# A change to a kernel

A Trainium2 kernel in raw Bass. Each change is traced through the code before it is run; then its result is given, and at the end why.

## The inputs

From the reference program:

~~~python
kernel_name = 'mk_gnn_preln_d2_gnn_r32_d9e01e'
~~~

The reference program's inputs, by name, type and shape:

~~~text
x: float32 [3125, 64]
src: int32 [103125]
dst: int32 [103125]
edge_attr_16: float32 [103125, 16]
edge_type_8: int32 [103125]
edge_weight1: float32 [103125, 1]
L0_gnn_weight: float32 [8, 64, 64]
L0_gnn_h_bias: float32 [64]
L0_gnn_loop_weight: float32 [64, 64]
L1_gnn_weights: float32 [5, 64, 128]
L1_gnn_biases: float32 [5, 64]
L1_gnn_edge_ws: float32 [5, 128, 16]
L1_gnn_edge_bs: float32 [5, 128]
L1_gnn_atts: float32 [5, 2, 128]
~~~

## The kernel

This version passes the check below. Parts that the changes do not touch are left out, as marked.

~~~python
from contextlib import ExitStack, contextmanager
import concourse.bass as bass
from concourse import mybir
ALU = mybir.AluOpType
ACT = mybir.ActivationFunctionType
AX = mybir.AxisListType.X
F32 = mybir.dt.float32
BF16 = mybir.dt.bfloat16
I32 = mybir.dt.int32
U16 = mybir.dt.uint16
P = 128
N, D = 3125, 64
NB = (N + P - 1) // P
NPAD = NB * P
NFULL = N // P
NREST = N - NFULL * P
E = 103125
R = 8
EF = 16
LAYERS, HEADS = 5, 2
NEG_SLOPE = 0.2
LN_EPS = 1e-5
BIG = 1e30
TE, KE = 125, 11
GE = E // (TE * KE)
BUF3 = 3
assert GE * TE * KE == E and GE % BUF3 == 0
G = 8
NG = 104
NT = NG * G
SL = NT * P
GS = G * P
assert NT >= (E + (P - 1) * NB) // P + 1
TURN = 26
NIT = NG // TURN
assert NIT * TURN == NG
NRB = G
TURNS = 4
W_PAY = EF + 4
UNITS = W_PAY // TURNS
ACC = 100
PER_BANK = 5
BANK = 512
NBANK = NB // PER_BANK
EA1 = EF + 1
LOOP = D + HEADS * EA1
XC = HEADS * D + 2 * HEADS
LB = 8
LH = LB // 2
PER_LAYER = 216
FILL_ROWS = SL // P // 16
SB = (NB + 3) // 4
HB = ((NB + 7) // 8, (NB + 3) // 8)
TC = (NT + P - 1) // P
CHUNKS = [(c, min(P, NT - c * P)) for c in range(TC)]
NODE_BATCHES = [(b, min(4, NB - b)) for b in range(0, NB, 4)]
class Order:
    def __init__(self, eng, sem):
        self.eng, self.sem, self.base, self.n = eng, sem, 0, 0
    def step(self, ins):
        self.n += 1
        ins.then_inc(self.sem, 1)
    def settle(self):
        self.eng.wait_ge(self.sem, self.base + self.n)
    def link(self, ins):
        self.step(ins)
        self.settle()
    @contextmanager
    def loop(self, count, per):
        base, n = self.base, self.n
        with self.eng.Fori(0, count) as i:
            self.base, self.n = base + n + i * per, 0
            yield i
            assert self.n == per, (self.n, per)
        self.base, self.n = base, n + count * per
def build_gnn(nc, x, src, dst, edge_attr_16, edge_type_8, edge_weight1, L0_gnn_weight, L0_gnn_h_bias,
              L0_gnn_loop_weight, L1_gnn_weights, L1_gnn_biases, L1_gnn_edge_ws, L1_gnn_edge_bs, L1_gnn_atts, out):
    def dram(name, shape, dt=F32):
        return nc.dram_tensor(name, shape, dt, kind="Internal").ap()
    rows_dram = dram("rows_dram", [GE, 2, TE * KE], U16)
    slots = dram("slots", [SL, W_PAY])
    fill_dram = dram("fill_dram", [SL + NPAD, 4])
    ea_dram = dram("ea_dram", [P, NT * EF])
    ce_dram = dram("ce_dram", [LAYERS, P, HEADS * NT])
    lohot_dram = dram("lohot_dram", [NG, P, GS], BF16)
# ... lines 86 to 89 left out
    with ExitStack() as ctx:
        def sb(name, shape, dt=F32, where=ctx):
            return where.enter_context(nc.sbuf_tensor(name, shape, dt))
        def sem(name):
            return ctx.enter_context(nc.semaphore(name))
        ps = ctx.enter_context(nc.psum_tensor("ps", [P, 8, BANK], F32))
        ident = sb("ident", [P, P])
        iota_row = sb("iota_row", [P, P])
        iota_col = sb("iota_col", [P, 1])
        ones = sb("ones", [P, P])
        zeros = sb("zeros", [P, BANK])
        gate = sb("gate", [P, 1], I32)
        gate2 = sb("gate2", [P, 1])
        gate_act = sb("gate_act", [P, 2])
        x_res = sb("x_res", [P, NB, D])
        h_sb = sb("h_sb", [P, NB, D])
        start_row = sb("start_row", [P, NB], I32)
        rel = sb("rel", [P, NT])
        idx = sb("idx", [P, NT + TURN * G], I32)
        tile_off = sb("tile_off", [1, NT], I32)
        lone = sb("lone", [P, NB])
        tile0 = sb("tile0", [P, NB])
        mean = sb("mean", [P, NB])
        var = sb("var", [P, NB])
        w_ext = sb("w_ext", [D, LAYERS, XC])
        edge_w = sb("edge_w", [HEADS * EA1, LAYERS, D])
        bias_out = sb("bias_out", [P, LAYERS, D])
        att_bias = sb("att_bias", [P, LAYERS, HEADS])
        with ExitStack() as prep:
            rows16 = sb("rows16", [GE, 2, KE * TE], U16, prep)
            edge_c = sb("edge_c", [TE, 6, GE, KE], F32, prep)
            lo_hot = sb("lo_hot", [TE, BUF3, KE, P], BF16, prep)
            hi_hot = sb("hi_hot", [TE, BUF3, KE, NB], BF16, prep)
            payload = sb("payload", [TE, BUF3, KE * W_PAY], F32, prep)
            snap = sb("snap", [P, BUF3, KE + 1, NB], F32, prep)
            picked = sb("picked", [TE, KE, NB], F32, prep)
            base_at = sb("base_at", [TE, KE], F32, prep)
            pos = sb("pos", [TE, BUF3, KE], I32, prep)
            hist = sb("hist", [P, NB], F32, prep)
            before = sb("before", [P, P], F32, prep)
            tiles_i = sb("tiles_i", [P, NB], I32, prep)
            tiles_f = sb("tiles_f", [P, NB], F32, prep)
            tiles_cum = sb("tiles_cum", [P, NB], F32, prep)
            first = sb("first", [P, NB], F32, prep)
            spare_row = sb("spare_row", [P, NB], F32, prep)
            before16 = sb("before16", [P, P], BF16, prep)
            ones16 = sb("ones16", [P, 1], BF16, prep)
            zeros16 = sb("zeros16", [P, BANK], BF16, prep)
            empty_slots = sb("empty_slots", [P, 4, W_PAY], F32, prep)
            empty_fill = sb("empty_fill", [P, FILL_ROWS, 4], F32, prep)
            w_types = sb("w_types", [D, R * D], F32, prep)
            w_loop = sb("w_loop", [D, D], F32, prep)
            bias_types = sb("bias_types", [P, D], F32, prep)
            tab0_sb = sb("tab0_sb", [P, R * D], F32, prep)
            hT = sb("hT", [D, NPAD], F32, prep)
            hT_block = sb("hT_block", [D, P], F32, prep)
            centred0 = sb("centred0", [P, NB, D], F32, prep)
            with ExitStack() as stage:
                edge_i = sb("edge_i", [GE, 3, KE * TE], I32, stage)
                edge_t = sb("edge_t", [GE, 6, KE, TE], F32, stage)
                part_i = sb("part_i", [GE, 2, KE * TE], I32, stage)
            with ExitStack() as stage:
                row_in = sb("row_in", [P, BUF3, 2, KE * TE], U16, stage)
# ... lines 153 to 155 left out
        ring = sb("ring", [P, TURN * G * P])
# ... lines 157 to 162 left out
        off_f = rest[0:1, 2 * NT:4 * NT].rearrange("p (a t) -> p a t", a=2)
        ea_pack = rest[:, 4 * NT:4 * NT + 2 * NG * EF].rearrange("p (q c) -> p q c", q=2)
        ce_size, onehot_size, sums_size = LAYERS * HEADS * NT, 2 * G * P, 2 * G * D
        ce_sb = left_over[:, 0:ce_size].rearrange("p (c t) -> p c t", t=NT)
# ... lines 167 to 169 left out
        centred = left_over[:, ce_size + onehot_size + sums_size:][:, 0:NB * D].rearrange("p (b d) -> p b d", d=D)
# ... lines 171 to 241 left out
        x_in = sem("x_in")
# ... lines 243 to 261 left out
        ea_out = [sem(f"ea_out{q}") for q in range(2)]
# ... lines 263 to 268 left out
        h_ready = sem("h_ready")
        loop_done = sem("loop_done")
        acc_read = sem("acc_read")
        back_packed = sem("back_packed")
# ... lines 273 to 278 left out
        tab0_out = sem("tab0_out")
        tab0_staged = sem("tab0_staged")
        off_ready = sem("off_ready")
        var_ready = sem("var_ready")
        std_ready = sem("std_ready")
# ... lines 284 to 349 left out
        def by_tile(line):
            whole = (NT // P) * P * P
            return (line[0:whole].rearrange("(c t e) -> t c e", t=P, e=P),
                    line[whole:SL].rearrange("(t e) -> t e", e=P))
        def bank(b, rows, cols, start=0):
            return ps[0:rows, b, start:start + cols]
        def acc_all(c0, c1):
            return ps[:, 0:NBANK, 0:PER_BANK * ACC].rearrange("p k (b c) -> p k b c", c=ACC)[:, :, :, c0:c1]
        @block.gpsimd
        def _(pool):
# ... lines 360 to 371 left out
            nc.gpsimd.memset(empty_slots[:], 0.0)
            nc.gpsimd.memset(x_res[:, NFULL, :], 0.0).then_inc(consts_ready, 1)
            pool.wait_ge(init_out, 32)
            def arrived(semaphore, value):
                pool.wait_ge(semaphore, value)
                order.settle()
                order.step(nc.gpsimd.tensor_tensor(gate[:], gate[:], gate[:], ALU.add))
            with order.loop(GE // BUF3, BUF3) as i:
                for q in range(BUF3):
                    arrived(pos_ready, i * BUF3 + q + 1)
                    for k in range(KE):
                        pool.indirect_dma_start(
                            slots, bass.IndirectOffsetOnAxis(ap=pos[:, q, k:k + 1], axis=0),
                            payload[:, q, k * W_PAY:(k + 1) * W_PAY], None).then_inc(scat[q], 16)
            pool.wait_ge(prep_over, 1)
            nc.gpsimd.iota(iota_tile[:], [[1, G], [G, NG]], base=0, channel_multiplier=0,
                           allow_small_or_imprecise_dtypes=True).then_inc(tiles_iota, 1)
            def gather(table, ring_rows, it):
                for j in range(TURN):
                    arrived(staged, it * TURN + j + 1)
                    for t in range(j * G, (j + 1) * G):
                        pool.indirect_dma_start(
                            ring_rows[:, t, :], None, table,
                            bass.IndirectOffsetOnAxis(ap=idx_stage[:, t:t + 1], axis=0),
                        ).then_inc(gathered[j], 16)
            pool.wait_ge(tab0_out, 16 * (NB + 1))
            with order.loop(NIT, TURN) as i:
                gather(tab0_rows, ring0, i)
            with order.loop(LAYERS, 2 + NG) as l:
                arrived(fill_ready, l + 1)
                for b in range(NB):
                    pool.indirect_dma_start(
                        fill_dram, bass.IndirectOffsetOnAxis(ap=start_row[:, b:b + 1], axis=0),
                        node_terms[:, b, :], None).then_inc(fill_out, 16)
                arrived(tab1_out, l * 16 + 16)
                with order.loop(NIT, TURN) as i:
                    gather(tab1, ring_rows, (l + 1) * NIT + i)
        @block.sync
        def _(sp):
            sp.dma_start(edge_i[:, 0, :], dst.rearrange("(g k) -> g k", g=GE)).then_inc(edges_in, 16)
            sp.dma_start(edge_i[:, 1, :], src.rearrange("(g k) -> g k", g=GE)).then_inc(edges_in, 16)
            sp.dma_start(edge_i[:, 2, :], edge_type_8.rearrange("(g k) -> g k", g=GE)).then_inc(edges_in, 16)
            sp.dma_start(edge_t[:, 0, :, :].rearrange("g k e -> g (k e)"),
                         edge_weight1.rearrange("(g k) o -> g (k o)", g=GE)).then_inc(edges_in, 16)
            sp.wait_ge(consts_ready, 1)
            sp.dma_start(x_res[:, 0:NFULL, :], nodes_in[0]).then_inc(x_in, 16)
            sp.dma_start(x_res[0:NREST, NFULL, :], nodes_in[1]).then_inc(x_in, 16)
            sp.dma_start(w_types[:].rearrange("i (r o) -> i r o", r=R),
                         L0_gnn_weight.rearrange("r i o -> i r o")).then_inc(w0_in, 16)
# ... lines 421 to 423 left out
            sp.dma_start(slots.rearrange("(p r c) w -> p r (c w)", p=P, c=4),
                         empty_slots[:].rearrange("p c w -> p (c w)").unsqueeze(1)
                         .to_broadcast([P, SL // (4 * P), 4 * W_PAY])).then_inc(init_out, 16)
            sp.dma_start(fill_dram[0:SL].rearrange("(p a r) c -> p a (r c)", p=P, r=FILL_ROWS),
                         empty_fill[:].rearrange("p r c -> p (r c)").unsqueeze(1)
                         .to_broadcast([P, SL // P // FILL_ROWS, FILL_ROWS * 4])).then_inc(init_out, 16)
            sp.wait_ge(edge_rows_ready, 2)
            sp.dma_start(rows_dram.rearrange("g a k -> g (a k)"),
                         rows16[:].rearrange("g a k -> g (a k)")).then_inc(rows_out, 16)
            sp.wait_ge(rows_out, 16)
            sp.wait_ge(edge_turn_used, KE)
            rows_flat = rows_dram.rearrange("g a k -> (g a k)")
            with sp.Fori(0, GE // BUF3) as i:
                for q in range(BUF3):
                    sp.wait_ge(payload_free, i * BUF3 + q + 1)
                    sp.dma_start(row_in[:, q, :, :].rearrange("p a k -> p (a k)"),
                                 rows_flat[bass.ds((i * BUF3 + q) * (2 * KE * TE), 2 * KE * TE)]
                                 .partition_broadcast(P)).then_inc(rows_in[q], 16)
                    sp.dma_start(payload[:, q, :].rearrange("e (k w) -> e k w", w=W_PAY)[:, :, 0:EF],
                                 edge_attr_16.rearrange("(g k e) f -> g e k f", k=KE, e=TE)
                                 [bass.ds(i * BUF3 + q, 1)].rearrange("o e k f -> (o e) k f")
                                 ).then_inc(rows_in[q], 16)
            sp.wait_ge(prep_over, 1)
            with sp.Fori(0, NRB // 2) as i:
                for q in range(2):
                    sp.wait_ge(back_packed, (i * 2 + q + 1) * UNITS)
                    sp.dma_start(back[:, q, :],
                                 slots_by_row[bass.ds(i * 2 + q, 1)].rearrange("o g c -> (o g) c")).then_inc(back_in[q], 16)
                    if q == 1:
                        for p in range(2):
                            sp.wait_ge(back_packed, (i * 2 + p + 3) * UNITS)
                            sp.dma_start(ea_dram[:, bass.ds((i * 2 + p) * (NG * EF), NG * EF)],
                                         ea_pack[:, p, :]).then_inc(ea_out[p], 16)
            sp.wait_ge(w1_zeroed, 1)
            sp.dma_start(w_ext[:, :, 0:HEADS * D], L1_gnn_weights.rearrange("l i o -> i l o")).then_inc(w1_in, 16)
            sp.dma_start(edge_nat[:], L1_gnn_edge_ws.rearrange("l c f -> c l f")).then_inc(w1_in, 16)
            sp.dma_start(bias_out[:], L1_gnn_biases.rearrange("l c -> (l c)").partition_broadcast(P)).then_inc(w1_in, 16)
            with nc.allow_non_contiguous_dma(reason="small weights, turned"):
                sp.dma_start(edge_bias[:], L1_gnn_edge_bs.rearrange("l c -> c l")).then_inc(w1_in, 16)
                for h in range(HEADS):
                    for side in range(2):
                        sp.dma_start(att[h * D:(h + 1) * D, :, side * HEADS + h],
                                     L1_gnn_atts[:, h, side * D:(side + 1) * D].rearrange("l c -> c l")).then_inc(w1_in, 16)
                    for l in range(LAYERS):
                        sp.dma_start(edge_w[h * EA1:h * EA1 + EF, l, :],
                                     L1_gnn_edge_ws[l, h * D:(h + 1) * D, :].rearrange("c f -> f c")).then_inc(w1_in, 16)
                    sp.dma_start(edge_w[h * EA1 + EF:(h + 1) * EA1, :, :],
                                 L1_gnn_edge_bs[:, h * D:(h + 1) * D].unsqueeze(0)).then_inc(w1_in, 16)
            sp.wait_ge(edge_att_ready, 1)
            for k in range(G):
                sp.dma_start(edge_att8[k * EF:(k + 1) * EF, k, :], edge_att[:]).then_inc(edge_att8_in, 16)
            sp.wait_ge(keys_ready, 1)
            whole, left = by_tile(lo_dram)
            sp.dma_start(whole, lo16[:, 0:NT // P, :]).then_inc(keys_out, 16)
# ... lines 478 to 481 left out
            def load_features(turns, i, j):
                sp.wait_ge(ea_used, turns * TURN + j + 1)
                sp.dma_start(ea_in_sb[:, j % 2, :],
                             ea_dram[:, bass.ds(i * (TURN * G * EF) + j * G * EF, G * EF)]).then_inc(ea_in[j % 2], 16)
            lo_rows = lo_dram.rearrange("(g s) -> g s", g=NG)
            sp.wait_ge(keys_out, 32)
            sp.wait_ge(ea_out[0], 16 * (NRB // 2 + 1))
            sp.wait_ge(ea_out[1], 16 * (NRB // 2 + 1))
            with sp.Fori(0, NIT) as i:
                for j in range(TURN):
                    sp.wait_ge(hots_made, i * TURN + j + 1)
# ... lines 493 to 496 left out
            sp.wait_ge(hots_out[1], 16 + 32 * (NG // 2))
            with sp.Fori(0, LAYERS) as l:
                with sp.Fori(0, NG // LB) as i:
                    for q in range(LB // 2):
# ... lines 501 to 514 left out
            sp.wait_ge(x_done, 1)
            sp.dma_start(out[0:NFULL * P].rearrange("(b p) d -> p b d", p=P), x_res[:, 0:NFULL, :]).then_inc(out_done, 16)
            sp.dma_start(out[NFULL * P:N], x_res[0:NREST, NFULL, :]).then_inc(out_done, 16)
            sp.wait_ge(out_done, 32)
        @block.tensor
        def _(pe):
# ... lines 521 to 541 left out
            def positions(i):
                for q in range(BUF3):
                    pe.wait_ge(pos_onehots, i * BUF3 + q + 1)
                    nc.tensor.matmul(bank(q, P, (KE + 1) * NB), zeros16[:, 0:P], zeros16[:, 0:(KE + 1) * NB],
                                     start=True, stop=True)
                    for k in range(KE):
                        mm = nc.tensor.matmul(
                            bank(q, P, (KE - k) * NB, (k + 1) * NB).rearrange("p (a b) -> p a b", b=NB),
                            lo_hot[:, q, k, :], hi_hot[:, q, k:k + 1, :].to_broadcast([TE, KE - k, NB]),
                            start=False, stop=True, skip_group_check=True)
                    mm.then_inc(counts_ready, 1)
                    pe.wait_ge(pos_masks, i * BUF3 + q + 1)
                    for k in range(KE):
                        nc.tensor.matmul(bank(3 + q, TE, 1, KE * NB + k), same[:, q, k, :], ones16[0:TE, :],
                                         start=True, stop=True)
                    pe.wait_ge(snap_ready, i * BUF3 + q + 2)
                    for k in range(KE):
                        mm = nc.tensor.matmul(bank(3 + q, TE, NB, k * NB), lo_hotT[:, q, k, :],
                                              snap[:, q, k, :], start=True, stop=True)
                    mm.then_inc(looked_up, 1)
            positions(0)
            pe.wait_ge(w0_in, 48)
            pe.wait_ge(h_ready, 1)
            for n, (b0, nb) in enumerate(NODE_BATCHES):
                if n >= 2:
# ... lines 567 to 577 left out
            def project(b):
                pe.wait_ge(block_ready, b + 1)
                nc.tensor.matmul(bank(7, P, R * D), hT_block[:], w_types[:],
                                 start=True, stop=True).then_inc(proj_done, 1)
# ... lines 582 to 585 left out
            def turn_lines(columns, b0, done):
                for c, rows in CHUNKS:
                    mm = nc.tensor.transpose(bank(b0 + c // 4, rows, P, (c % 4) * P), columns[:, c * P:c * P + rows], ident[:])
                mm.then_inc(done, 1)
            def turn_rows(columns, b0, done):
                for u in range(G):
                    mm = nc.tensor.transpose(bank(b0 + u // 4, NG, P, (u % 4) * P), columns[:, u * NG:(u + 1) * NG], ident[:])
                mm.then_inc(done, 1)
            def arrived(semaphore, value, b):
                pe.wait_ge(semaphore, value)
                nc.tensor.matmul(bank(b, P, 1), zeros[:, 0:P], zeros[:, 0:1], start=True, stop=True)
# ... lines 597 to 607 left out
            def zero_acc(waits):
                pe.wait_ge(acc_read, waits)
                for k in range(NBANK):
                    mm = nc.tensor.matmul(bank(k, P, PER_BANK * ACC), zeros[:, 0:P], zeros[:, 0:PER_BANK * ACC],
                                          start=True, stop=True)
                mm.then_inc(sums_used, 2)
            def edge_products(i, j):
                q = j % 2
                pe.wait_ge(ea_in[q], i * (8 * TURN) + (j // 2 + 1) * 16)
                nc.tensor.transpose(bank(5, P, P, q * P), ea_in_sb[:, q, :], ident[:]).then_inc(ea_back_turned, 1)
                arrived(ea_turned_ready, i * TURN + j + 1, 6)
                nc.tensor.matmul(bank(6, P, G * LAYERS * HEADS, q * P), ea_turned[:, q, :],
                                 edge_att8[:].rearrange("p k c -> p (k c)"), start=True, stop=True).then_inc(ce_done, 1)
# ... lines 621 to 636 left out
            pe.wait_ge(w1_in, 16 * (4 + 2 * HEADS + HEADS * (LAYERS + 1)))
            pe.wait_ge(back_packed, (NRB + 2) * UNITS)
            for l in range(LAYERS):
                mm = nc.tensor.transpose(bank(5, P, D, l * D), w_ext[:, l, 0:HEADS * D], ident[0:D, 0:D])
# ... lines 641 to 660 left out
            with pe.Fori(0, LAYERS) as l:
# ... lines 662 to 717 left out
                for k in range(NBANK):
                    nc.tensor.matmul(bank(k, P, PER_BANK * ACC), zeros[:, 0:P], zeros[:, 0:PER_BANK * ACC],
                                     start=True, stop=True)
                with pe.Fori(0, NIT) as i:
                    add_up(onehot[:], sums_in[:], (l + 1) * NIT + i, i)
                for n in range(NB):
# ... lines 724 to 734 left out
                                          edge_w[:, bass.ds(l, 1), :].rearrange("k o c -> k (o c)"),
                                          start=True, stop=True)
                mm.then_inc(edge_out_done, 1)
        @block.vector
        def _(dve):
            order = Order(dve, dve_steps)
            V = nc.vector
            V.memset(empty_fill[:, :, 0:2], 0.0)
            V.memset(empty_fill[:, :, 2:4], -BIG)
            dve.wait_ge(consts_ready, 1)
            order.step(V.tensor_scalar(ident[:], iota_row[:], iota_col[:, 0:1], None, ALU.is_equal))
            order.step(V.tensor_scalar(before[:], iota_row[:], iota_col[:, 0:1], None, ALU.is_gt))
            order.link(V.tensor_scalar(before16[:], iota_row[:], iota_col[:, 0:1], None, ALU.is_gt))
            V.memset(empty_slots[:, :, EF + 1:EF + 2], -9999.0).then_inc(empty_ready, 1)
            dve.wait_ge(edges_in, 64)
            order.step(V.tensor_scalar(part_i[:, 0, :], edge_i[:, 0, :], P - 1, None, ALU.bitwise_and))
            order.link(V.tensor_scalar(part_i[:, 1, :], edge_i[:, 0, :], 7, None, ALU.arith_shift_right))
            V.tensor_copy(rows16[:, 0, :], edge_i[:, 0, :]).then_inc(edge_rows_ready, 1)
            V.tensor_copy(rows16[:, 1, :], part_i[:, 0, :]).then_inc(edge_rows_ready, 1)
            V.tensor_copy(edge_t[:, 1:4, :, :].rearrange("g a k e -> g a (k e)"), edge_i[:])
            V.tensor_copy(edge_t[:, 4:6, :, :].rearrange("g a k e -> g a (k e)"), part_i[:]).then_inc(edge_cols_ready, 1)
            for k in range(KE):
                dve.wait_ge(edge_turned, k + 1)
                last = V.tensor_copy(edge_c[:, :, :, k],
                                     bank(k % 2, TE, 6 * GE).rearrange("e (a g) -> e a g", a=6))
                last.then_inc(edge_turn_used, 1)
            dve.wait_ge(edge_turn_used, KE)
            def edge_onehots(g, q):
                V.tensor_tensor(lo_hot[:, q, :, :], iota_row[0:TE, :].unsqueeze(1).to_broadcast([TE, KE, P]),
                                edge_c[:, 4, bass.ds(g, 1), :].rearrange("e o k -> e (o k)")
                                .unsqueeze(2).to_broadcast([TE, KE, P]), ALU.is_equal)
                return V.tensor_tensor(hi_hot[:, q, :, :], iota_row[0:TE, 0:NB].unsqueeze(1).to_broadcast([TE, KE, NB]),
                                       edge_c[:, 5, bass.ds(g, 1), :].rearrange("e o k -> e (o k)")
                                       .unsqueeze(2).to_broadcast([TE, KE, NB]), ALU.is_equal)
            with dve.Fori(0, GE // BUF3) as i:
                for q in range(BUF3):
                    dve.wait_ge(hist_used, i * BUF3 + q + 1)
                    edge_onehots(i * BUF3 + q, q).then_inc(hist_onehots, 1)
            dve.wait_ge(hist_used, GE + 1)
            V.tensor_copy(hist[:], bank(6, P, NB)).then_inc(hist_read, 1)
            dve.wait_ge(prefix_done, 1)
            order.link(V.tensor_scalar(tiles_f[:], bank(7, P, NB, 32), float(P - 1), None, ALU.add))
            order.link(V.tensor_copy(tiles_i[:], tiles_f[:]))
            order.link(V.tensor_scalar(tiles_i[:], tiles_i[:], 7, None, ALU.arith_shift_right))
            order.link(V.tensor_copy(tiles_f[:], tiles_i[:]))
            order.link(V.tensor_tensor_scan(tiles_cum[:], ones[:, 0:NB], tiles_f[:], 0.0, ALU.mult, ALU.add))
            order.link(V.tensor_tensor(tile0[:], tiles_cum[:], tiles_f[:], ALU.subtract))
            order.link(V.scalar_tensor_tensor(out=first[:], in0=tile0[:], scalar=float(P), in1=bank(7, P, NB),
                                              op0=ALU.mult, op1=ALU.add))
            order.step(V.tensor_scalar(lone[:], hist[:], 0.0, None, ALU.is_equal))
            order.link(V.tensor_tensor(tiles_cum[:], spare_row[:], first[:], ALU.subtract))
            order.link(V.tensor_tensor(tiles_cum[:], tiles_cum[:], lone[:], ALU.mult))
            order.link(V.tensor_tensor(start_row[:], tiles_cum[:], first[:], ALU.add))
            V.tensor_copy(snap[:, BUF3 - 1, KE, :], first[:]).then_inc(snap_ready, 1)
            def positions(i):
                for q in range(BUF3):
                    g = i * BUF3 + q
                    prev = (q - 1) % BUF3
                    edge_onehots(g, q).then_inc(pos_onehots, 1)
                    dve.wait_ge(rows_in[q], i * 32 + 32)
                    V.tensor_scalar(lo_hotT[:, q, :, :].rearrange("p k e -> p (k e)"), row_in[:, q, 1, :],
                                    iota_col[:, 0:1], None, ALU.is_equal)
                    order.link(V.tensor_tensor(same[:, q, :, :],
                                               row_in[0:TE, q, 0, :].rearrange("p (k e) -> p k e", e=TE),
                                               edge_c[:, 1, bass.ds(g, 1), :].rearrange("e o k -> e (o k)")
                                               .unsqueeze(2).to_broadcast([TE, KE, TE]), ALU.is_equal))
                    V.tensor_tensor(same[:, q, :, :], same[:, q, :, :],
                                    before16[0:TE, 0:TE].unsqueeze(1).to_broadcast([TE, KE, TE]),
                                    ALU.mult).then_inc(pos_masks, 1)
                    V.tensor_copy(payload[:, q, :].rearrange("e (k w) -> e k w", w=W_PAY)[:, :, EF:W_PAY],
                                  edge_c[:, 0:4, bass.ds(g, 1), :].rearrange("e a o k -> e (o k) a"))
                    dve.wait_ge(counts_ready, g + 1)
                    dve.wait_ge(snap_ready, g + 1)
                    V.tensor_tensor(snap[:, q, :, :], bank(q, P, (KE + 1) * NB).rearrange("p (k b) -> p k b", b=NB),
                                    snap[:, prev, KE:KE + 1, :].to_broadcast([P, KE + 1, NB]),
                                    ALU.add).then_inc(snap_ready, 1)
                    dve.wait_ge(looked_up, g + 1)
                    order.link(V.tensor_tensor(picked[:], bank(3 + q, TE, KE * NB).rearrange("e (k b) -> e k b", b=NB),
                                               hi_hot[:, q, :, :], ALU.mult))
                    order.link(V.tensor_reduce(base_at[:], picked[:], AX, ALU.add))
                    V.tensor_tensor(pos[:, q, :], base_at[:], bank(3 + q, TE, KE, KE * NB),
                                    ALU.add).then_inc(pos_ready, 1)
            positions(0)
            def layernorm(x_sums, h_out, centred, n):
                order.link(V.tensor_reduce(mean[:], x_sums[:], AX, ALU.add))
                order.link(V.tensor_scalar(mean[:], mean[:], -1.0 / D, None, ALU.mult))
                order.link(V.tensor_tensor(centred, x_sums[:], mean[:].unsqueeze(2).to_broadcast([P, NB, D]), ALU.add))
                order.link(V.tensor_tensor(h_out[:], centred, centred, ALU.mult))
                order.link(V.tensor_reduce(var[:], h_out[:], AX, ALU.add))
                V.tensor_scalar(var[:], var[:], 1.0 / D, LN_EPS, ALU.mult, ALU.add).then_inc(var_ready, 1)
                dve.wait_ge(std_ready, n)
                order.link(V.reciprocal(var[:], var[:]))
                order.link(V.tensor_tensor(centred, centred, var[:].unsqueeze(2).to_broadcast([P, NB, D]), ALU.mult))
                last = V.tensor_scalar(h_out[:], centred, 0.0, None, ALU.max)
                if n == 1:
                    last.then_inc(h_ready, 1)
                else:
                    order.link(last)
            dve.wait_ge(x_in, 32)
            layernorm(x_res, h_sb, centred0[:], 1)
            for n, (b0, nb) in enumerate(NODE_BATCHES):
                dve.wait_ge(hT_turned, n + 1)
                V.tensor_copy(hT[:, b0 * P:(b0 + nb) * P], bank(6 + n % 2, D, nb * P)).then_inc(hT_ready[n % 2], 1)
            dve.wait_ge(loop_done, 1)
            V.tensor_tensor(x_res[:].rearrange("p b d -> p (b d)"), x_res[:].rearrange("p b d -> p (b d)"),
                            ps[:].rearrange("p k c -> p (k c)")[:, 0:NB * D], ALU.add).then_inc(acc_read, 1)
            dve.wait_ge(w0_in, 48)
            V.memset(gate2[:], 0.0).then_inc(tab0_out, 16)
            dve.wait_ge(tab0_out, 16)
            V.tensor_copy(hT_block[:], hT[:, 0:P]).then_inc(block_ready, 1)
            def add_bias(b):
                dve.wait_ge(proj_done, b + 1)
                dve.wait_ge(tab0_out, b * 16 + 16)
                V.tensor_tensor(tab0_sb[:].rearrange("p (r d) -> p r d", d=D),
                                bank(7, P, R * D).rearrange("p (r d) -> p r d", d=D),
                                bias_types[:].unsqueeze(1).to_broadcast([P, R, D]), ALU.add).then_inc(tab0_staged, 1)
            with order.loop(GE // BUF3 - 1, 3 * BUF3) as i:
                positions(i + 1)
                add_bias(i)
                V.tensor_scalar(hT_block[:], hT[:, bass.ds((i + 1) * P, P)], 0.0, None, ALU.add).then_inc(block_ready, 1)
            add_bias(NB - 1)
            for q in range(BUF3):
                dve.wait_ge(scat[q], GE // BUF3 * 16 * KE)
            order.link(V.memset(gate2[:], 0.0))
            V.memset(gate2[:], 0.0).then_inc(prep_over, 1)
            dve.wait_ge(prep_over, 1)
            V.memset(edge_att8[:], 0.0)
            V.memset(att[:], 0.0).then_inc(w1_zeroed, 1)
            V.memset(ea_pack[:, :, 0:1], 0.0).then_inc(back_packed, 2 * UNITS)
            for q in range(2):
                V.memset(gate2[:], 0.0).then_inc(ea_out[q], 16)
                dve.wait_ge(ea_out[q], 16)
            with dve.Fori(0, NRB // 2) as i:
                for q in range(2):
                    for k in range(UNITS):
                        u = i * 2 + q
                        dve.wait_ge(back_turned, u * UNITS + k + 1)
                        turned = bank(k, P, TURNS * NG).rearrange("p (w g) -> p w g", g=NG)
                        if k == 0:
                            dve.wait_ge(ea_out[q], i * 16 + 16)
                        if k < EF // TURNS:
                            features = ea_pack[:, q, :].rearrange("p (g f) -> p f g", f=EF)
                            V.tensor_scalar(features[:, k * TURNS:(k + 1) * TURNS, :], turned, 0.0, None,
                                            ALU.add).then_inc(back_packed, 1)
                        else:
                            V.tensor_scalar(pay[:, :, bass.ds(u * NG, NG)], turned, 0.0, None, ALU.add).then_inc(back_packed, 1)
            dve.wait_ge(back_packed, (NRB + 2) * UNITS)
            order.step(V.scalar_tensor_tensor(out=idx0_f[:], in0=pay[:, 2, :], scalar=float(R), in1=pay[:, 3, :],
                                              op0=ALU.mult, op1=ALU.add))
# ... lines 884 to 907 left out
            V.tensor_copy(att_bias[:].rearrange("p l h -> p (l h)"), bank(6, P, LAYERS * HEADS, 64))
            V.tensor_copy(edge_att[:], bank(6, EF, LAYERS * HEADS, 32)).then_inc(edge_att_ready, 1)
            order.step(V.memset(keys[:], -1.0))
            order.link(V.tensor_scalar(hi_i[:], idx[:, 0:NT], 7, None, ALU.arith_shift_right))
# ... lines 912 to 932 left out
            for k, flags in enumerate((head_run[:, GS - 1:GS], tail_run[:, 0:1])):
                V.tensor_copy(carry_col[0:NG, 0:4], flags.to_broadcast([NG, 4])).then_inc(flags_cols, 1)
                dve.wait_ge(flags_turned, k + 1)
                order.link(V.tensor_copy(row_flags[0:4, 2 * k, :], bank(7, 4, P, k * P)))
# ... lines 937 to 941 left out
            with dve.Fori(0, NIT) as i:
                for j in range(TURN):
# ... lines 944 to 958 left out
                    V.tensor_scalar(ce_sb[:, :, bass.ds(t0, G)],
                                    bank(6, P, G * LAYERS * HEADS, q * P).rearrange("p (u c) -> p c u", u=G),
                                    0.0, None, ALU.add).then_inc(ea_used, 1)
                    r = j * G
                    dve.wait_ge(gathered[j], i * (16 * G) + 16 * G)
# ... lines 964 to 990 left out
            def spread_back(values, spread, r, l):
                for h in range(HEADS):
                    order.step(V.tensor_tensor_scan(spread[:, h, ::-1], keep_back_neg[:, ::-1], values[:, h, ::-1], -BIG,
                                                    ALU.add, ALU.max))
                order.settle()
                carry(spread[:, :, 0], HEADS, 2, True, -BIG, r, l)
                for h in range(HEADS):
                    order.step(V.scalar_tensor_tensor(out=spread[:, h, :], in0=tail_neg[:], scalar=carry_in[0:NG, h:h + 1],
                                                      in1=spread[:, h, :], op0=ALU.add, op1=ALU.max))
                order.settle()
            with order.loop(LAYERS, PER_LAYER) as l:
                V.tensor_scalar(h_sb[:], h_sb[:], 0.0, None, ALU.max).then_inc(h_ready, 1)
                for n, (b0, nb) in enumerate(NODE_BATCHES):
                    if n % 2 == 0:
# ... lines 1005 to 1012 left out
                V.scalar_tensor_tensor(out=node_terms[:, :, HEADS:], in0=loop_w[:], scalar=NEG_SLOPE,
                                       in1=loop_w[:], op0=ALU.mult, op1=ALU.max).then_inc(fill_ready, 1)
                at_src_t = at_src.rearrange("p b h -> p h b")
                order.link(V.tensor_copy(s_src3[:, 0, :, :], at_src_t))
# ... lines 1017 to 1021 left out
                with order.loop(NG // LB, 4) as i:
                    for half in range(2):
                        for q in range(half * LH, half * LH + LH):
# ... lines 1025 to 1027 left out
                            V.tensor_tensor(
                                sj_picked[:, q % LH, :, :, :],
                                bank(4 + q % LH, P, G * HEADS * NB).rearrange("p (u h b) -> p u h b", u=G, h=HEADS),
                                hi_hot_n[:, q, :].rearrange("p (u b) -> p u b", u=G).unsqueeze(2)
                                .to_broadcast([P, G, HEADS, NB]), ALU.mult).then_inc(sj_read, 1)
                        dve.wait_ge(sj_read, l * NG + i * LB + half * LH + LH + LB)
                        order.link(V.tensor_reduce(sj_part[:].rearrange("p h t -> p t h"),
# ... lines 1035 to 1092 left out
                with order.loop(NIT, TURN) as i:
                    for j in range(TURN):
# ... lines 1095 to 1111 left out
                        V.tensor_tensor(edge_sums[:, :, :, 0:EF],
                                        ea_in_sb[:, q, :].rearrange("p (t f) -> p t f", t=G).unsqueeze(2)
                                        .to_broadcast([P, G, HEADS, EF]),
                                        w.unsqueeze(3).to_broadcast([P, G, HEADS, EF]), ALU.mult).then_inc(ea_used, 1)
                        V.tensor_tensor(edge_sums[:, :, :, EF], w, w_loop_t, ALU.add)
                        V.tensor_scalar(sums_in[:, q, :, LOOP:ACC], w_loop_t, 0.0, None, ALU.add)
# ... lines 1118 to 1124 left out
                dve.wait_ge(xt_back, l * 16 + 16)
                weight_sums = sums[:, :, D:LOOP].rearrange("p b (h f) -> p b h f", h=HEADS)[:, :, :, EF]
                no_edges = lone[:].unsqueeze(2).to_broadcast([P, NB, HEADS])
                V.tensor_tensor(weight_sums, weight_sums, no_edges, ALU.add).then_inc(sums_copied, 1)
                order.link(V.tensor_tensor(loop_w[:], sums[:, :, LOOP:ACC], no_edges, ALU.add))
                for h in range(HEADS):
                    order.link(V.tensor_tensor(tmp_nodes, xt_sb[:, :, h * D:(h + 1) * D],
                                               loop_w[:, :, h:h + 1].to_broadcast([P, NB, D]), ALU.mult))
                    order.link(V.tensor_tensor(sums[:, :, 0:D], sums[:, :, 0:D], tmp_nodes, ALU.add))
                dve.wait_ge(edge_out_done, l + 1)
                order.link(V.tensor_tensor(tmp_nodes, ps[:].rearrange("p k c -> p (k c)")[:, 0:NB * D]
                                           .rearrange("p (b d) -> p b d", d=D), sums[:, :, 0:D], ALU.add))
                order.link(V.scalar_tensor_tensor(out=h_sb[:], in0=tmp_nodes, scalar=1.0 / HEADS,
                                                  in1=bias_out[:, bass.ds(l, 1), :].to_broadcast([P, NB, D]),
                                                  op0=ALU.mult, op1=ALU.add))
            V.tensor_tensor(x_res[:], x_res[:], h_sb[:], ALU.add).then_inc(x_done, 1)
        @block.scalar
        def _(act):
            order = Order(act, act_steps)
            act.wait_ge(consts_ready, 1)
            order.link(nc.scalar.copy(gate_act[:, 0:1], ones[:, 0:1]))
            nc.scalar.copy(gate_act[:, 1:2], gate_act[:, 0:1]).then_inc(payload_free, BUF3)
            def free_payload(i, q):
                act.wait_ge(payload_free, i * BUF3 + q + BUF3)
                act.wait_ge(scat[q], i * (16 * KE) + 16 * KE)
                nc.scalar.copy(gate_act[:, 1:2], gate_act[:, 0:1]).then_inc(payload_free, 1)
            def store_table(b):
                act.wait_ge(tab0_staged, b + 1)
                act.dma_start(tab0_blocks[bass.ds(b, 1)].rearrange("o p c -> (o p) c"), tab0_sb[:]).then_inc(tab0_out, 16)
            act.wait_ge(var_ready, 1)
            nc.scalar.activation(var[:], var[:], ACT.Sqrt).then_inc(std_ready, 1)
            for q in range(BUF3):
                free_payload(0, q)
            with act.Fori(0, GE // BUF3 - 1) as i:
                free_payload(i + 1, 0)
                free_payload(i + 1, 1)
                store_table(i)
                free_payload(i + 1, 2)
            store_table(NB - 1)
            with act.Fori(0, NIT) as i:
                for j in range(TURN):
                    act.wait_ge(hots_made, i * TURN + j + 3)
                    act.dma_start(lohot_dram[bass.ds(i * TURN + j, 1)].rearrange("o p s -> (o p) s"),
                                  lo_hot0[:, j % 2, :]).then_inc(hots_out[j % 2], 16)
                    act.dma_start(hihot_dram[bass.ds(i * TURN + j, 1)].rearrange("o p s -> (o p) s"),
                                  hi_hot0[:, j % 2, :]).then_inc(hots_out[j % 2], 16)
            act.wait_ge(ce_filled, 1)
            act.dma_start(ce_dram.rearrange("l p c -> p l c"),
                          ce_sb.rearrange("p (l h) t -> p l (h t)", h=HEADS)).then_inc(ce_out, 16)
            act.wait_ge(var_ready, 2)
            nc.scalar.activation(var[:], var[:], ACT.Sqrt).then_inc(std_ready, 1)
            def arrived(semaphore, value):
                act.wait_ge(semaphore, value)
                order.settle()
                order.step(nc.scalar.copy(gate_act[:, 1:2], gate_act[:, 0:1]))
            with order.loop(LAYERS, 1) as l:
                for n, (b0, nb) in enumerate(NODE_BATCHES):
                    if n % 2 == 1:
                        act.wait_ge(hT_turned, (l + 1) * SB + n + 1)
                        nc.scalar.copy(hT_l[:, b0 * P:(b0 + nb) * P], bank(6, D, nb * P)).then_inc(hT_ready[1], 1)
                act.dma_start(slot_vals[:].rearrange("p h t -> p (h t)"),
                              ce_dram[bass.ds(l, 1)].rearrange("o p c -> (o p) c")).then_inc(ce_in, 16)
                for n, (b0, nb) in enumerate(NODE_BATCHES):
                    act.wait_ge(xt_done, l * SB + n + 1)
                    nc.scalar.copy(xt_sb[:, b0:b0 + nb, :].rearrange("p b c -> p (b c)"),
                                   bank(n % 4, P, nb * HEADS * D)).then_inc(xt_copied, 1)
                act.wait_ge(xt_copied, l * SB + SB)
                act.dma_start(tab1.rearrange("(b p) c -> p b c", p=P), xt_sb[:]).then_inc(tab1_out, 16)
                act.wait_ge(fill_out, l * (16 * NB) + 16 * NB)
                act.wait_ge(tab1_out, l * 16 + 16)
                act.wait_ge(s_src_ready, l + 1)
                act.dma_start(filled[0:NG].rearrange("g s c -> g (s c)"),
                              fill_dram[0:SL].rearrange("(g s) c -> g (s c)", g=NG)).then_inc(fill_in, 16)
                arrived(shifted, l + 1)
# ... lines 1199 to 1201 left out
                for h in range(HEADS):
                    act.wait_ge(loops_turned, l * HEADS + h + 1)
                    nc.scalar.copy(loop_vals[:, h, :].rearrange("p (k c) -> p k c", k=2),
                                   ps[:, 4 + 2 * h:6 + 2 * h, 0:NT // 2]).then_inc(loops_copied, 1)
                act.dma_start(xt_sb[:], tab1.rearrange("(b p) c -> p b c", p=P)).then_inc(xt_back, 16)
                for n, (b0, nb) in enumerate(NODE_BATCHES):
                    act.wait_ge(sums_turned, l * SB + n + 1)
                    nc.scalar.copy(sumsT[:, b0 * P:(b0 + nb) * P],
                                   bank(5 + n % 2, HEADS * EA1, nb * P)).then_inc(sumsT_ready, 1)
_OUTS = [((N, D), "float32")]
_INS = ["x", "src", "dst", "edge_attr_16", "edge_type_8", "edge_weight1", "L0_gnn_weight", "L0_gnn_h_bias",
        "L0_gnn_loop_weight", "L1_gnn_weights", "L1_gnn_biases", "L1_gnn_edge_ws", "L1_gnn_edge_bs", "L1_gnn_atts"]
def kernel(**inputs):
# ... lines 1215 to 1220 left out
    for name in _INS:
        a = _np.ascontiguousarray(inputs[name])
        arrays[f"in_{name}_dram"] = a
        args.append(nc.dram_tensor(f"in_{name}_dram", a.shape, _mybir.dt.from_np(a.dtype), kind="ExternalInput").ap())
    for i, (shape, dtype) in enumerate(_OUTS):
        dt = _mybir.dt.from_np(_np.dtype(dtype))
        args.append(nc.dram_tensor(f"out_{i}_dram", shape, dt, kind="ExternalOutput").ap())
# ... lines 1228 to 1231 left out
~~~

## The check

Each version is built for the chip and then run in the instruction-level simulator with its race detector on. The run must end, and the outputs must be finite and agree with the reference within bounds. A version can fail by a data race, a semaphore race, a deadlock, NaN or inf, wrong values, a read of memory that it has not written, or a refusal by the build. The simulator fills memory that was never written with NaN and refuses most reads of bytes that still belong to an earlier tile.

## Change 1, to the kernel above

~~~diff
--- before.py
+++ after.py
@@ -118,6 +118,8 @@
         with ExitStack() as prep:
             rows16 = sb("rows16", [GE, 2, KE * TE], U16, prep)
             edge_c = sb("edge_c", [TE, 6, GE, KE], F32, prep)
+            iota16 = sb("iota16", [P, P], BF16, prep)
+            edge_parts = sb("edge_parts", [TE, 2, GE, KE], BF16, prep)
             lo_hot = sb("lo_hot", [TE, BUF3, KE, P], BF16, prep)
             hi_hot = sb("hi_hot", [TE, BUF3, KE, NB], BF16, prep)
             payload = sb("payload", [TE, BUF3, KE * W_PAY], F32, prep)
@@ -444,16 +446,12 @@
                                  [bass.ds(i * BUF3 + q, 1)].rearrange("o e k f -> (o e) k f")
                                  ).then_inc(rows_in[q], 16)
             sp.wait_ge(prep_over, 1)
+            sp.wait_ge(tab0_out, 16 * (NB + 1))
             with sp.Fori(0, NRB // 2) as i:
                 for q in range(2):
                     sp.wait_ge(back_packed, (i * 2 + q + 1) * UNITS)
                     sp.dma_start(back[:, q, :],
                                  slots_by_row[bass.ds(i * 2 + q, 1)].rearrange("o g c -> (o g) c")).then_inc(back_in[q], 16)
-                    if q == 1:
-                        for p in range(2):
-                            sp.wait_ge(back_packed, (i * 2 + p + 3) * UNITS)
-                            sp.dma_start(ea_dram[:, bass.ds((i * 2 + p) * (NG * EF), NG * EF)],
-                                         ea_pack[:, p, :]).then_inc(ea_out[p], 16)
             sp.wait_ge(w1_zeroed, 1)
             sp.dma_start(w_ext[:, :, 0:HEADS * D], L1_gnn_weights.rearrange("l i o -> i l o")).then_inc(w1_in, 16)
             sp.dma_start(edge_nat[:], L1_gnn_edge_ws.rearrange("l c f -> c l f")).then_inc(w1_in, 16)
@@ -753,18 +751,37 @@
             V.tensor_copy(rows16[:, 1, :], part_i[:, 0, :]).then_inc(edge_rows_ready, 1)
             V.tensor_copy(edge_t[:, 1:4, :, :].rearrange("g a k e -> g a (k e)"), edge_i[:])
             V.tensor_copy(edge_t[:, 4:6, :, :].rearrange("g a k e -> g a (k e)"), part_i[:]).then_inc(edge_cols_ready, 1)
+            def layernorm(x_sums, h_out, centred, n):
+                order.link(V.tensor_reduce(mean[:], x_sums[:], AX, ALU.add))
+                order.link(V.tensor_scalar(mean[:], mean[:], -1.0 / D, None, ALU.mult))
+                order.link(V.tensor_tensor(centred, x_sums[:], mean[:].unsqueeze(2).to_broadcast([P, NB, D]), ALU.add))
+                order.link(V.tensor_tensor(h_out[:], centred, centred, ALU.mult))
+                order.link(V.tensor_reduce(var[:], h_out[:], AX, ALU.add))
+                V.tensor_scalar(var[:], var[:], 1.0 / D, LN_EPS, ALU.mult, ALU.add).then_inc(var_ready, 1)
+                dve.wait_ge(std_ready, n)
+                order.link(V.reciprocal(var[:], var[:]))
+                order.link(V.tensor_tensor(centred, centred, var[:].unsqueeze(2).to_broadcast([P, NB, D]), ALU.mult))
+                last = V.tensor_scalar(h_out[:], centred, 0.0, None, ALU.max)
+                if n == 1:
+                    last.then_inc(h_ready, 1)
+                else:
+                    order.link(last)
+            dve.wait_ge(x_in, 32)
+            layernorm(x_res, h_sb, centred0[:], 1)
             for k in range(KE):
                 dve.wait_ge(edge_turned, k + 1)
                 last = V.tensor_copy(edge_c[:, :, :, k],
                                      bank(k % 2, TE, 6 * GE).rearrange("e (a g) -> e a g", a=6))
                 last.then_inc(edge_turn_used, 1)
             dve.wait_ge(edge_turn_used, KE)
+            order.step(V.tensor_copy(iota16[:], iota_row[:]))
+            order.link(V.tensor_copy(edge_parts[:], edge_c[:, 4:6]))
             def edge_onehots(g, q):
-                V.tensor_tensor(lo_hot[:, q, :, :], iota_row[0:TE, :].unsqueeze(1).to_broadcast([TE, KE, P]),
-                                edge_c[:, 4, bass.ds(g, 1), :].rearrange("e o k -> e (o k)")
+                V.tensor_tensor(lo_hot[:, q, :, :], iota16[0:TE, :].unsqueeze(1).to_broadcast([TE, KE, P]),
+                                edge_parts[:, 0, bass.ds(g, 1), :].rearrange("e o k -> e (o k)")
                                 .unsqueeze(2).to_broadcast([TE, KE, P]), ALU.is_equal)
-                return V.tensor_tensor(hi_hot[:, q, :, :], iota_row[0:TE, 0:NB].unsqueeze(1).to_broadcast([TE, KE, NB]),
-                                       edge_c[:, 5, bass.ds(g, 1), :].rearrange("e o k -> e (o k)")
+                return V.tensor_tensor(hi_hot[:, q, :, :], iota16[0:TE, 0:NB].unsqueeze(1).to_broadcast([TE, KE, NB]),
+                                       edge_parts[:, 1, bass.ds(g, 1), :].rearrange("e o k -> e (o k)")
                                        .unsqueeze(2).to_broadcast([TE, KE, NB]), ALU.is_equal)
             with dve.Fori(0, GE // BUF3) as i:
                 for q in range(BUF3):
@@ -815,23 +832,6 @@
                     V.tensor_tensor(pos[:, q, :], base_at[:], bank(3 + q, TE, KE, KE * NB),
                                     ALU.add).then_inc(pos_ready, 1)
             positions(0)
-            def layernorm(x_sums, h_out, centred, n):
-                order.link(V.tensor_reduce(mean[:], x_sums[:], AX, ALU.add))
-                order.link(V.tensor_scalar(mean[:], mean[:], -1.0 / D, None, ALU.mult))
-                order.link(V.tensor_tensor(centred, x_sums[:], mean[:].unsqueeze(2).to_broadcast([P, NB, D]), ALU.add))
-                order.link(V.tensor_tensor(h_out[:], centred, centred, ALU.mult))
-                order.link(V.tensor_reduce(var[:], h_out[:], AX, ALU.add))
-                V.tensor_scalar(var[:], var[:], 1.0 / D, LN_EPS, ALU.mult, ALU.add).then_inc(var_ready, 1)
-                dve.wait_ge(std_ready, n)
-                order.link(V.reciprocal(var[:], var[:]))
-                order.link(V.tensor_tensor(centred, centred, var[:].unsqueeze(2).to_broadcast([P, NB, D]), ALU.mult))
-                last = V.tensor_scalar(h_out[:], centred, 0.0, None, ALU.max)
-                if n == 1:
-                    last.then_inc(h_ready, 1)
-                else:
-                    order.link(last)
-            dve.wait_ge(x_in, 32)
-            layernorm(x_res, h_sb, centred0[:], 1)
             for n, (b0, nb) in enumerate(NODE_BATCHES):
                 dve.wait_ge(hT_turned, n + 1)
                 V.tensor_copy(hT[:, b0 * P:(b0 + nb) * P], bank(6 + n % 2, D, nb * P)).then_inc(hT_ready[n % 2], 1)
@@ -1161,6 +1161,10 @@
                 store_table(i)
                 free_payload(i + 1, 2)
             store_table(NB - 1)
+            with act.Fori(0, NRB // 2) as i:
+                for q in range(2):
+                    act.wait_ge(back_packed, (i * 2 + q + 3) * UNITS)
+                    act.dma_start(ea_dram[:, bass.ds((i * 2 + q) * (NG * EF), NG * EF)], ea_pack[:, q, :]).then_inc(ea_out[q], 16)
             with act.Fori(0, NIT) as i:
                 for j in range(TURN):
                     act.wait_ge(hots_made, i * TURN + j + 3)
~~~

### Trace

1. Hunks in order.
 - `iota16` [P, P] BF16 and `edge_parts` [TE, 2, GE, KE] BF16 are placed in `prep` after `edge_c`; later prep buffers move up.
 - SP gains `sp.wait_ge(tab0_out, 16 * (NB + 1))` and loses the `ea_dram` stores, with their `back_packed` waits and `ea_out` increments.
 - On Vector, `layernorm` and its first call move before the `edge_c` copies.
 - Two bf16 copies are added, and `edge_onehots` reads them.
 - On Scalar, the `ea_dram` stores appear after `store_table(NB - 1)`.

2. Space. GE = 103125 / 1375 = 75. `iota16` takes 256 B and `edge_parts` 2·75·11·2 = 3300 B, so 3556 B per partition. Printed prep buffers sum to about 70.8 KB, and the first stage adds 16500 + 33000 + 11000 = 60500 B. With roughly 33 KB of printed permanent buffers this gives about 168 KB. The prep side is far under the 208 KiB usable per partition, and buffers after `prep` start where prep started, so their total does not change.

3. Legality and values of the new operands. Channel 4 is `dst & 127`, at most 127; channel 5 is `dst >> 7`, at most 24. Integers up to 127 are exact in bf16, so `is_equal` still gives exact 0/1. Both inputs start at partition 0 in SBUF. `edge_c[:, 4:6]` is [TE, 2, GE, KE], matching `edge_parts[:]`; channel 4 becomes index 0 and 5 becomes index 1, both used so.

4. Are those bytes written before the first read? `dve.wait_ge(edge_turn_used, KE)` covers the eleven copies into `edge_c`. Then `order.step(...iota16...)` and `order.link(...edge_parts...)` follow; `settle` waits for base + n, which includes both. `iota_row` was waited on through `consts_ready`. The Trainium skill's Vector engine page warns that the DRAIN after every DVE op does not make a same-engine read after write safe; here a semaphore wait does. The first `edge_onehots` comes after it.

5. Can `layernorm` run early? It needs `x_in` 32. SP issues both `x_in` loads after only `consts_ready`, which Pool raises before its `init_out` wait. It then needs `std_ready` 1: Scalar waits `consts_ready`, makes two copies, waits `var_ready` 1 and runs Sqrt. Nothing on that route needs `edge_turned`. PE's printed `h_ready` wait stands after `positions(0)`, so an earlier increment only satisfies it sooner. Lines 521–541 on PE are unseen, but they cannot be starved of anything later than the moved call by a call that always ends.

6. Step counts and scope. The moved links are all outside `order.loop`, and two steps are added outside too. `base + n` at each settle therefore still equals the issued steps, and `assert self.n == per` concerns loops only. `layernorm` stays in the same function, so a later call in the unseen lines finds it. Its buffers `mean`, `var`, `h_sb`, `centred0` are not in the first stage, so `edge_t`, still read by PE, is untouched.

7. Units of the moved store. UNITS = 20/4 = 5. Vector starts `back_packed` at 10 and gives `ea_out[q]` 16.
 - u = 0: SP waits 5, loads; Vector adds 5, reaching 15; Scalar waits (0+0+3)·5 = 15 and stores `ea_pack[:, 0, :]`, bringing `ea_out[0]` to 32.
 - u = 2 (i = 1, q = 0): Vector waits `ea_out[0]` at 32 before overwriting that half; Scalar waits 25.
 - u = 7: Scalar waits 50, and Vector's total is 10 + 8·5 = 50.
 
 Final `ea_out[q]` is 16 + 4·16 = 80, and SP's later wait is 16·5 = 80. Each `ea_out[q]` has one DMA in flight, since the next half is packed only after the previous full increment. No wait can be met by a partial mixture.

8. Queue progress. Scalar reaches the stores after `store_table(24)`, whose `tab0_staged` comes before `prep_over` on Vector. The `hots_made` loop comes after on Scalar; Vector makes those after all packing. SP no longer blocks on 15..50, only on 5..40 for loads. Vector's u = 2 waits on Scalar's store of u = 0, which waits on nothing later. No cycle.

9. What ordering went with SP's removed waits? The last was `back_packed` at 50, so the weight loads followed all packing. Now SP leaves at 40, so `w_ext`, `edge_nat`, `bias_out`, `edge_bias`, `att` and `edge_w` may load while units 6 and 7 are transposed and packed. `w_ext`, `bias_out` and `edge_w` are printed as separate permanent tensors. `att` is zeroed by Vector before the first packing, so sharing with `back`, `pay` or `ea_pack` would already spoil it. The places of `edge_nat` and `edge_bias` are in left-out lines; an overlap with `back` or `ea_pack` there would be a race, but nothing printed shows one. PE still waits `back_packed` at (8+2)·5 = 50 before its weight work.

10. Why the new SP wait, and is it enough? `prep_over` does not cover Scalar's last DMA out of `tab0_sb`. Summing printed buffers, `tab0_sb` moves from about 49020..51068 to 52576..54624 from the prep start. `ring` starts near there too. If `ring0` is TURN·G·D floats, it takes 53248 bytes, so the moved buffer could spill into whatever follows, whose exact view is left out. `ea_pack` starts 4·NT floats into `rest`. `pay` is written only after `back_turned`, hence after a `back` load, hence after `tab0_out` 16·26 = 416. That total is one Vector 16 plus 25 DMAs of 16, so it means every store has landed. Pool's gathers wait for the same value.

11. Other shifted tenants. `hT`, `hT_block` and `centred0` may now lie under `ea_pack`. The last PE read of `hT_block` is closed by `proj_done` in `add_bias(NB - 1)`; `centred0` is Vector's own. PE reads of `same` and `lo_hotT` are closed by `looked_up`, `row_in` loads by `rows_in`, and Pool's payload reads by `scat[q]`, all before `prep_over`. `edge_att8` and `att` are memset straight after `prep_over`, without the `tab0_out` wait; their addresses are left out, so only an unseen placement over `tab0_sb` could hurt.

12. Weighing. Exactness, counts and progress all close. The riskiest new access is the reuse of the shifted `tab0_sb` bytes, closed for the loads and what follows them by `sp.wait_ge(tab0_out, 16 * (NB + 1))`. What remains is a possible race through unseen placement of `edge_nat`, `edge_bias` or the early memsets. The forecast is a pass, with a data race as the residual risk.

Verdict before the run: it passes the check (chance of passing: 84 in 100).

### Result

The version passed the check.

## Why change 1 passed

A near version failed with a data race:

~~~text
RaceCondition: Single-core race (core 0)
WRITE(ring) without proper synchronization with prior op READ(tab0_sb) that updates tab0_out to 416, but this WRITE only waited on tab0_out >= 400. Both are SDMA packets (numbered per (queue, engine) ring, over the whole run, in the order their producers registered them): prior is packets on HWDGE queue of Activation (qActDynamicHW) engines 0,1,2,3,4,5,6,7,8,9,10,11,12,13,14,15 (#24 on engine 0); current is packets on HWDGE queue of SP (qSPDynamicHW) engines 0,1,2,3,4,5,6,7,8,9,10,11,12 (#162 on engine 0): different DMA queues, and nothing but a waited semaphore orders packets across queues. R [cut]
[cut]
~~~

From that version to this one:

~~~diff
--- before.py
+++ after.py
@@ -447,4 +447,5 @@
                                  ).then_inc(rows_in[q], 16)
             sp.wait_ge(prep_over, 1)
+            sp.wait_ge(tab0_out, 16 * (NB + 1))
             with sp.Fori(0, NRB // 2) as i:
                 for q in range(2):
~~~

The weakest place is the memory that `ring` takes over from `prep`. The two new prep tensors push `tab0_sb` up by about 256 + 3300 = 3556 bytes per partition, and Scalar's last `store_table(NB - 1)` may still be reading it by DMA when Vector raises `prep_over`. SP's first loads into `back` follow `prep_over`, which says nothing of that store.

The line that holds is `sp.wait_ge(tab0_out, 16 * (NB + 1))`. Vector adds 16 and 25 stores add 16 each, so 16·26 = 416 is reached only when every store has landed.

The near version differs by that line alone. Its message names a WRITE to `ring` on SP's queue against a READ of `tab0_sb` on Scalar's queue that brings `tab0_out` to 416, with only 400 waited on. The 400 fits Vector's last `add_bias` (24·16 + 16), which leaves the last store open. The writing DMA is likely the load of `back`; its placement is left out.

The rule comes from the message, that only a waited semaphore orders packets across queues, and the DMA page agrees: wait for the first DMA's full completion increment.

On a chip. No chip run of this version is shown, and a pass in the simulator leaves that open.

The trace in hindsight. The forecast was right. Step 10 decided it: it found the store that `prep_over` does not cover and counted the 416 that closes it.

The result settles, for this simulator run, the doubts left in steps 9 and 11 over the unseen places of `edge_nat`, `edge_bias`, `edge_att8` and `att`; those steps, and step 10's guess at the size of `ring0`, rested on left-out lines.

To carry over. When new buffers shift a scoped region that later tensors reuse, list the DMAs still reading or writing the old tenants and check that each new writer is ordered after a wait for their full completion count, made by its own engine or by one whose later increment it waits for.
